# Order and pacing of the indirect gathers on the GpSimd queue, for both the gate/up phase and the down phase

A Trainium2 kernel in raw Bass, reviewed for correctness before it was run.

## The reference

~~~python
import numpy as np
import jax
import jax.numpy as jnp
def _softmax(x, axis=-1):
    return jax.nn.softmax(x, axis=axis)
def _gelu(x):
    return jax.nn.gelu(x, approximate=True)
def _silu(x):
    return jax.nn.silu(x)
def _sigmoid(x):
    return jax.nn.sigmoid(x)
def _layernorm(x, axis=-1, eps=1e-05):
    m = jnp.mean(x, axis=axis, keepdims=True)
    v = jnp.var(x, axis=axis, keepdims=True)
    return (x - m) / jnp.sqrt(v + eps)
def _scatter_add(tgt, idx, src, axis=0):
    return tgt.at[idx].add(src)
def _segment_sum(src, seg, n):
    return jax.ops.segment_sum(src, seg, n)
kernel_name = 'mk_cond_resid_d2_seqx_r8_4ebedf'
def setup_inputs(seed: int=0):
    np.random.seed(seed)
    _w = jnp.asarray
    def _rec_inputs():
        import jax
        import jax.numpy as jnp
        _rk = jax.random.key(seed)
        x = 7.22e-05 + 1 * jax.random.normal(jax.random.fold_in(_rk, 1), (64, 32, 512), jnp.float32)
        _lenS = 32 - jax.random.randint(jax.random.fold_in(_rk, 7), (64,), 0, max(1, 32 // 4) + 1, jnp.int32)
        _lenS2 = 32 - jax.random.randint(jax.random.fold_in(_rk, 8), (64,), 0, max(1, 32 // 4) + 1, jnp.int32)
        itok_B_2_6 = jax.random.randint(jax.random.fold_in(_rk, 11), (64,), 2, 7, jnp.int32)
        itok_B_0_15 = jax.random.randint(jax.random.fold_in(_rk, 12), (64,), 0, 16, jnp.int32)
        return (x, itok_B_2_6, itok_B_0_15)
    x, itok_B_2_6, itok_B_0_15 = _rec_inputs()
    def _L0_cond_setup():
        import jax, jax.numpy as jnp
        import numpy as np
        B, N, H, F = (4, 64, 512, 1376)
        L, R, RANK = (1, 16, 16)
        SCALE = 0.5
        key = jax.random.key(seed)
        ks = jax.random.split(key, 12)
        nrm = lambda k, shape, fan: jax.random.normal(k, shape, jnp.float32) * fan ** (-0.5)
        inp = {'x': jax.random.normal(ks[0], (B, N, H), jnp.float32), 'W_gate': nrm(ks[1], (F, H), H), 'W_up': nrm(ks[2], (F, H), H), 'W_down': nrm(ks[3], (H, F), F), 'A_gate': nrm(ks[4], (L, R, RANK, H), H), 'B_gate': nrm(ks[5], (L, R, F, RANK), RANK), 'A_up': nrm(ks[6], (L, R, RANK, H), H), 'B_up': nrm(ks[7], (L, R, F, RANK), RANK), 'A_down': nrm(ks[8], (L, R, RANK, F), F), 'B_down': nrm(ks[9], (L, R, H, RANK), RANK), 'lora_indices': jax.random.randint(ks[10], (B,), 0, R), 'layer_idx': 0}
        return inp
    _L0_cond_all = _L0_cond_setup()
    _L0_cond_in = {k: v for k, v in _L0_cond_all.items() if k in ('W_gate', 'W_up', 'W_down', 'A_gate', 'B_gate', 'A_up', 'B_up', 'A_down', 'B_down')}
    del _L0_cond_all
    def _L1_cond_setup():
        import jax, jax.numpy as jnp
        import numpy as np
        B, C, T = (64, 32, 512)
        S, D = (16, 32)
        key = jax.random.key(seed)
        k1, k2, k3 = jax.random.split(key, 3)
        x = jax.random.normal(k1, (B, C, T), dtype=jnp.float32)
        condition = jax.random.randint(k2, (B,), 0, S, dtype=jnp.int64)
        bound = float(np.sqrt(6.0 / C))
        weights = jax.random.uniform(k3, (S, C, D), dtype=jnp.float32, minval=-bound, maxval=bound)
        return {'x': x, 'condition': condition, 'weights': weights}
    _L1_cond_all = _L1_cond_setup()
    _L1_cond_in = {k: v for k, v in _L1_cond_all.items() if k in ('weights',)}
    del _L1_cond_all
    return {'x': x, 'itok_B_2_6': itok_B_2_6, 'itok_B_0_15': itok_B_0_15, 'L0_cond_W_gate': _L0_cond_in['W_gate'], 'L0_cond_W_up': _L0_cond_in['W_up'], 'L0_cond_W_down': _L0_cond_in['W_down'], 'L0_cond_A_gate': _L0_cond_in['A_gate'], 'L0_cond_B_gate': _L0_cond_in['B_gate'], 'L0_cond_A_up': _L0_cond_in['A_up'], 'L0_cond_B_up': _L0_cond_in['B_up'], 'L0_cond_A_down': _L0_cond_in['A_down'], 'L0_cond_B_down': _L0_cond_in['B_down'], 'L1_cond_weights': _L1_cond_in['weights']}
def reference(x, itok_B_2_6, itok_B_0_15, L0_cond_W_gate, L0_cond_W_up, L0_cond_W_down, L0_cond_A_gate, L0_cond_B_gate, L0_cond_A_up, L0_cond_B_up, L0_cond_A_down, L0_cond_B_down, L1_cond_weights):
    import jax
    import jax.numpy as jnp
    def _L0_cond_ref(x, W_gate, W_up, W_down, A_gate, B_gate, A_up, B_up, A_down, B_down, lora_indices, layer_idx):
        import jax, jax.numpy as jnp
        import numpy as np
        B, N, H, F = (4, 64, 512, 1376)
        L, R, RANK = (1, 16, 16)
        SCALE = 0.5
        def lora_add(base, inp, A, B):
            Ab = A[layer_idx][lora_indices]
            Bb = B[layer_idx][lora_indices]
            t = jnp.einsum('bri,bni->bnr', Ab, inp)
            return base + jnp.einsum('bor,bnr->bno', Bb, t) * SCALE
        gate = lora_add(jnp.einsum('bnh,fh->bnf', x, W_gate), x, A_gate, B_gate)
        up = lora_add(jnp.einsum('bnh,fh->bnf', x, W_up), x, A_up, B_up)
        act = jax.nn.silu(gate) * up
        down = lora_add(jnp.einsum('bnf,hf->bnh', act, W_down), act, A_down, B_down)
        return down
    def _L1_cond_ref(x, condition, weights):
        import jax, jax.numpy as jnp
        import numpy as np
        B, C, T = (64, 32, 512)
        S, D = (16, 32)
        W = weights[condition]
        return jnp.einsum('bct,bcd->bdt', x, W)
    x = x + _L0_cond_ref(x, L0_cond_W_gate, L0_cond_W_up, L0_cond_W_down, L0_cond_A_gate, L0_cond_B_gate, L0_cond_A_up, L0_cond_B_up, L0_cond_A_down, L0_cond_B_down, itok_B_2_6, 0)
    x = x + _L1_cond_ref(x, itok_B_0_15, L1_cond_weights)
    return x
_drawn_inputs = setup_inputs
def setup_inputs(seed=0):
    import zlib
    import numpy as np
    out = dict(_drawn_inputs(seed))
    spreads = {}
    factors = {}
    for name, (base, spread) in spreads.items():
        noise = np.random.default_rng([zlib.crc32(name.encode()), seed]).standard_normal(out[name].shape)
        drawn = base * np.exp(spread * noise) if base else spread * noise
        out[name] = jnp.asarray(drawn.astype(out[name].dtype))
    for name, factor in factors.items():
        out[name] = (out[name] * factor).astype(out[name].dtype)
    return out
~~~

## The kernel before

This version passed the check below.

Parts that the change does not touch are left out, as marked.

~~~python
from contextlib import ExitStack
import concourse.bass as bass
from concourse import mybir
F32 = mybir.dt.float32
F32R = mybir.dt.float32r
I32 = mybir.dt.int32
ALU = mybir.AluOpType
ACT = mybir.ActivationFunctionType
P = 128
SEQS, CH, H = 64, 32, 512
F = 1376
ADAPTERS, RANK = 16, 16
LORA_SCALE = 0.5
TILE_SEQS = P // CH
TILES = SEQS // TILE_SEQS
PAIRS = TILES // 2
KH = H // P
RR = TILE_SEQS * RANK
BLOCK = 32
SECTIONS = [(0, 352), (352, 512), (864, 512)]
NS = len(SECTIONS)
UNITS = [(s, t) for s in range(NS) for t in range(2)]
NU = len(UNITS)
TC = 2 * RR
S0 = SECTIONS[0][1]
W0 = TC + S0 + TC
CHUNKS = [(c, min(P, F - c)) for c in range(0, F, P)]
NC = len(CHUNKS)
LAST = CHUNKS[-1][1]
A_GU = KH * 2 * RANK
A_DN = NC * RANK
WD = RR + H + RR
HALF = (RR + H) // 2
PIECE = 512
SLOTS = 5
SETS = 3
COLS = 2 * TILE_SEQS + 3
PIECES = [(m, s, k) for s in range(NS) for m in ("gate", "up") for k in range(KH)]
GU_PIECES = len(PIECES)
PIECES += [("down", c, 0) for c in range(NC)]
def pieces_to(m, s, k):
    return PIECES.index((m, s, k)) + 1
def build(nc, x, xT, w_gate, w_up, w_down, a_gu_rows, a_dn_rows, b_rows0, b_rows1, b_rows2, b_dn_rows, mix_rows,
          which, low, out):
    b_gu_rows = [b_rows0, b_rows1, b_rows2]
    actT_dram = nc.dram_tensor("actT_dram", (TILES, F, P), F32, kind="Internal").ap()
    with ExitStack() as ctx:
        def sb(name, shape, dt=F32, stack=None):
            return (stack or ctx).enter_context(nc.sbuf_tensor(name, shape, dt))
        def sem(name):
            return ctx.enter_context(nc.semaphore(name))
# ... lines 52 to 77 left out
        with ExitStack() as first_half:
            w_hi, w_lo = {}, {}
            for s, (_, n) in enumerate(SECTIONS):
                for m in ("gate", "up"):
                    cols = W0 if m == "gate" and s == 0 else n
                    w_hi[m, s] = sb(f"w_{m}_hi{s}", [P, KH, cols], F32R, first_half)
                    w_lo[m, s] = sb(f"w_{m}_lo{s}", [P, KH, cols], F32R, first_half)
# ... lines 85 to 102 left out
        banks = [ctx.enter_context(nc.psum_tensor(f"bank{i}", [P, 512], F32)) for i in range(8)]
# ... lines 104 to 114 left out
        b_landed = by_tile("b_landed")
        spilled = [sem(f"spilled{s}") for s in range(NS)]
        actT_landed = by_tile("actT_landed")
        x_landed = by_tile("x_landed")
# ... lines 119 to 126 left out
        w_hi_ready = sem("w_hi_ready")
        w_ready = sem("w_ready")
        x_first_hi_ready = sem("x_first_hi_ready")
        x_first_ready = sem("x_first_ready")
# ... lines 131 to 140 left out
        silu_ready = sem("silu_ready")
        act_ready = sem("act_ready")
        act_turned = sem("act_turned")
        t_done = by_tile("t_done")
# ... lines 145 to 163 left out
        out_ready = sem("out_ready")
        down_done = sem("down_done")
        down_lora_done = sem("down_lora_done")
        mix_done = sem("mix_done")
        def reached(engine, semaphore, value):
            if not isinstance(value, int) or value > 0:
                engine.wait_ge(semaphore, value)
        def nth(step, m, e):
            return step * (m // 2 + 1) if isinstance(m, int) else step // 2 * (m + 2 - e)
        def w_block(w, m, s):
            return w[m, s][:, :, :]
        def bank_set(pr, k):
            return SETS if isinstance(pr, int) and (pr, k) == (0, SETS) else k % SETS
        def own_cols(m, s):
            return slice(TC, TC + S0) if m == "gate" and s == 0 else slice(0, SECTIONS[s][1])
        def a_cols(t):
            return slice(0, TC) if t == 0 else slice(TC + S0, W0)
        def a_part(w, t):
            return w_block(w, "gate", 0)[:, :, a_cols(t)].rearrange("p k (q c) -> p q k c", q=TILE_SEQS)
        def gate_at(s, t):
            return TC if s == 0 and t == 0 else 0
        def t_at(t):
            return slice(0, TC) if t == 0 else slice(S0, S0 + TC)
        def slot_view(n):
            m, at, k = PIECES[n]
            if m == "down":
                rows_, i = CHUNKS[at][1], at % SLOTS
# ... lines 191 to 194 left out
        def wd_a(w, e):
            c = slice(0, RR) if e == 0 else slice(RR + H, WD)
            return w[:, :, c].rearrange("p c (q r) -> p q c r", q=TILE_SEQS)
        def down_halves(e):
# ... lines 199 to 201 left out
        def last_halves():
            return [(half, *down_halves(1)[half]) for half in (1, 0)]
        def td_at(e):
            return ps_down[0][0][:, 0:RR] if e == 0 else ps_down[1][1][:, H - HALF:HALF]
        block = ctx.enter_context(nc.Block())
        @block.sync
        def _(sp):
# ... lines 209 to 211 left out
            def load_gate_up(n0, n1):
                for n in range(n0, n1):
                    m, s, k = PIECES[n]
                    c0, cols = SECTIONS[s]
                    src = {"gate": w_gate, "up": w_up}[m][:, KH * c0 + k * cols:KH * c0 + (k + 1) * cols]
                    sp.dma_start(slot_view(n)[0], src).then_inc(gu_landed[n], 16)
            def load_down(c0, c1):
                for c in range(c0, c1):
                    if c >= SLOTS:
                        sp.wait_ge(w_ready, GU_PIECES + c - SLOTS + 1)
                    f0, rows_ = CHUNKS[c]
                    sp.dma_start(slot_view(GU_PIECES + c)[0], w_down[f0:f0 + rows_, :])\
                        .then_inc(wd_landed[c % SLOTS], 16)
            def spill(pr, s):
                c0, n = SECTIONS[s]
                sp.wait_ge(act_turned, NU * pr + 2 * s + 2)
                for q in range(TILE_SEQS):
                    at = (q % 2) * 2 * BLOCK
                    sp.dma_start(
# ... lines 231 to 233 left out
                        .then_inc(spilled[s], 16)
            def pair(pr, first=False, last=False, down=()):
                if not last:
                    load_xT(pr + 1, 0)
                    load_xT(pr + 1, 1)
                if not first:
                    spill(pr - 1, 2)
                for s in range(2):
                    for c0, c1 in down[s:s + 1]:
                        load_down(c0, c1)
                    if last and s == 1:
                        sp.wait_ge(w_ready, len(PIECES))
                        load_actT(0, 0)
                    spill(pr, s)
            def load_actT(m, e):
                for s in range(NS):
                    sp.wait_ge(spilled[s], 64 * (m // 2 + 1) if isinstance(m, int) else 64 * PAIRS)
                reached(sp, actT_ready, m - 1)
                reached(sp, down_done, m - 2)
                sp.dma_start(
                    actT_raw[e][:, 0:(NC - 1) * P].rearrange("p (c n) -> p c n", n=P),
                    actT_dram[bass.ds(m, 1), 0:(NC - 1) * P, :].rearrange("o (c p) n -> p (o c) n", p=P))\
                    .then_inc(actT_landed[e], 16)
                sp.dma_start(
                    actT_raw[e][0:LAST, (NC - 1) * P:NC * P],
                    actT_dram[bass.ds(m, 1), (NC - 1) * P:F, :].rearrange("o p n -> p (o n)"))\
                    .then_inc(actT_landed[e], 16)
            def load_x(m, e):
                reached(sp, out_ready, m - 1)
                sp.dma_start(x_sb[e][:, :], x[bass.ds(m * P, P), :]).then_inc(x_landed[e], 16)
            def store(m, e):
                sp.wait_ge(out_ready, m + 1)
                sp.dma_start(out[bass.ds(m * P, P), :], out_sb[e][:, :]).then_inc(stored[e], 16)
            sp.dma_start(xT_raw[0][:, 0:P], xT[0:P, 0:P]).then_inc(x_first_landed, 16)
            load_gate_up(0, 1)
            sp.dma_start(xT_raw[0][:, P:KH * P], xT[0:P, P:KH * P]).then_inc(xT_landed[0], 16)
            load_gate_up(1, 2 * KH)
            load_xT(0, 1)
            load_gate_up(2 * KH, GU_PIECES)
            pair(0, first=True, down=[(0, SLOTS)])
            pair(1, down=[(SLOTS, SLOTS + 3), (SLOTS + 3, NC)])
            for pr in range(2, PAIRS - 1):
                pair(pr)
            pair(PAIRS - 1, last=True)
            sp.wait_ge(wide_done, 1)
            load_x(0, 0)
            load_actT(1, 1)
            load_x(1, 1)
            spill(PAIRS - 1, 2)
            load_actT(2, 0)
            load_actT(3, 1)
            store(0, 0)
            load_x(2, 0)
            for j in range(1, TILES // 2 - 1):
                load_actT(2 * j + 2, 0)
                store(2 * j - 1, 1)
                load_x(2 * j + 1, 1)
                load_actT(2 * j + 3, 1)
                store(2 * j, 0)
                load_x(2 * j + 2, 0)
            store(TILES - 3, 1)
            load_x(TILES - 1, 1)
            store(TILES - 2, 0)
            for i, (_, cols, _) in enumerate(last_halves()):
                sp.wait_ge(out_ready, TILES + i)
                sp.dma_start(out[(TILES - 1) * P:TILES * P, cols], out_sb[1][:, cols]).then_inc(stored[1], 16)
            sp.wait_ge(stored[0], 16 * (TILES // 2))
            sp.wait_ge(stored[1], 16 * (TILES // 2 + 1))
        @block.gpsimd
        def _(pool):
            def gather(dst, src, tile, col):
                return pool.indirect_dma_start(
                    dst, None, src, bass.IndirectOffsetOnAxis(ap=rows[:, tile, col:col + 1], axis=0))
            def gather_a(pr, t):
                reached(pool, a_ready[t], pr)
                for q in range(TILE_SEQS):
                    gather(a_raw[t][:, q, :], a_gu_rows, 2 * pr + t, q).then_inc(a_landed[t], 16)
            def gather_b(pr, s, t):
                n = SECTIONS[s][1]
                reached(pool, b_ready[t], NS * pr + s)
                gather(b_raw[t][:, 0:2 * n], b_gu_rows[s], 2 * pr + t, TILE_SEQS).then_inc(b_landed[t], 16)
            def pair(pr, first=False, last=False):
                if first:
                    gather_b(pr, 1, 0)
                if not last:
                    gather_a(pr + 1, 0)
                if first:
                    gather_b(pr, 1, 1)
                if not last:
                    gather_a(pr + 1, 1)
                for s in range(2 if first else 1, NS):
                    gather_b(pr, s, 0)
                    gather_b(pr, s, 1)
                if not last:
                    gather_b(pr + 1, 0, 0)
                    gather_b(pr + 1, 0, 1)
            def gather_a_dn(m):
                reached(pool, a_dn_ready, m - 1)
                for q in range(TILE_SEQS):
                    gather(a_dn_raw[m % 2][:, q, :], a_dn_rows, m, TILE_SEQS + 1 + q).then_inc(a_dn_landed[m % 2], 16)
            def gather_b_dn(m):
                reached(pool, b_dn_ready, m - 1)
                gather(b_dn_raw[m % 2][:, :], b_dn_rows, m, 2 * TILE_SEQS + 1).then_inc(b_dn_landed[m % 2], 16)
            def gather_mix(m):
                reached(pool, mix_ready, m - 1)
                gather(mix_raw[m % 2][:, :], mix_rows, m, 2 * TILE_SEQS + 2).then_inc(mix_landed[m % 2], 16)
            pool.wait_ge(rows_ready, 1)
            gather_a(0, 0)
            gather_b(0, 0, 0)
            gather_a(0, 1)
            gather_b(0, 0, 1)
            for pr in range(PAIRS):
                pair(pr, first=pr == 0, last=pr == PAIRS - 1)
            gather_mix(0)
            pool.wait_ge(w_ready, len(PIECES))
            gather_a_dn(0)
            pool.wait_ge(wide_done, 1)
            gather_a_dn(1)
            gather_b_dn(0)
            for m in range(2, TILES):
                gather_a_dn(m)
                gather_b_dn(m - 1)
                gather_mix(m - 1)
            gather_b_dn(TILES - 1)
            gather_mix(TILES - 1)
        @block.scalar
        def _(sc):
            def hi(dst, src):
                return nc.scalar.activation(dst, src, ACT.Copy)
            def split_x(pr, t):
                sc.wait_ge(xT_landed[t], 16 * (pr + 1))
                reached(sc, xT_used[t], pr)
                hi(xT_hi[t][:, :], xT_raw[t][:, :]).then_inc(xT_hi_ready[t], 1)
            def split_a(pr, t):
                sc.wait_ge(a_landed[t], 16 * TILE_SEQS * (pr + 1))
                reached(sc, t_done[t], pr)
                hi(a_part(w_hi, t), a_raw[t][:, :, :].rearrange("p q (k c) -> p q k c", k=KH))\
                    .then_inc(a_hi_ready[t], 1)
            def split_b(pr, s, t):
                n = SECTIONS[s][1]
                sc.wait_ge(b_landed[t], 16 * (NS * pr + s + 1))
                reached(sc, section_done[t], NS * pr + s)
                hi(b_gu[t][:, 0:2 * n], b_raw[t][:, 0:2 * n]).then_inc(b_hi_ready[t], 1)
            def split_weights(n0, n1):
                for n in range(n0, n1):
                    raw, to = slot_view(n)
                    if n < GU_PIECES:
                        sc.wait_ge(gu_landed[n], 16)
                    else:
                        c = n - GU_PIECES
                        if c == 0:
                            sc.wait_ge(w_ready, GU_PIECES)
                        sc.wait_ge(wd_landed[c % SLOTS], 16 * (c // SLOTS + 1))
                    hi(to("hi"), raw).then_inc(w_hi_ready, 1)
            def split_t(pr, t):
                sc.wait_ge(t_turned, 2 * pr + t + 1)
                reached(sc, section_done[t], NS * pr)
                hi(tT_hi[t][:, :, :], tT_raw[:, :, :]).then_inc(tT_hi_ready[t], 1)
            def silu(pr, k):
                s, t = UNITS[k]
                n = SECTIONS[s][1]
                at = gate_at(s, t)
                sc.wait_ge(section_done[t], NS * pr + s + 1)
                reached(sc, act_turned, NU * pr + k - 1)
                nc.scalar.activation(act[k % 2][:, 0:n], ps_gate[bank_set(pr, k)][:, at:at + n], ACT.Silu)\
                    .then_inc(silu_ready, 1)
            def pair(pr, last=False, down=()):
                split_t(pr, 0)
                silu(pr - 1, 5)
                split_b(pr, 0, 1)
                split_t(pr, 1)
                for k in range(2):
                    silu(pr, k)
                    split_b(pr, 1, k)
                    for n0, n1 in down[k:k + 1]:
                        split_weights(n0, n1)
                if not last:
                    split_a(pr + 1, 0)
                    split_a(pr + 1, 1)
                for k in range(2, 4):
                    silu(pr, k)
                    split_b(pr, 2, k - 2)
                    for n0, n1 in down[k:k + 1]:
                        split_weights(n0, n1)
                    if not last:
                        split_x(pr + 1, k - 2)
                if not last:
                    silu(pr, 4)
                    split_b(pr + 1, 0, 0)
            sc.dma_start(which_sb[:, :, :], which).then_inc(which_landed, 16)
            sc.dma_start(low_rows[:, :], low).then_inc(low_landed, 16)
            sc.wait_ge(x_first_landed, 16)
# ... lines 426 to 454 left out
            d = GU_PIECES
            pair(1, down=[(d, d + 3), (d + 3, d + 6), (d + 6, d + 9), (d + 9, d + 11)])
            for pr in range(2, PAIRS - 1):
                pair(pr)
            pair(PAIRS - 1, last=True)
            def split_a_dn(m, e):
                sc.wait_ge(a_dn_landed[e], nth(64, m, e))
                reached(sc, down_done, m - 1)
                hi(wd_a(wd_hi, e), a_dn_raw[e].rearrange("p q (c r) -> p q c r", c=NC)).then_inc(a_dn_hi_ready, 1)
            def split_actT(m, e):
                sc.wait_ge(actT_landed[e], nth(32, m, e))
                reached(sc, down_done, m - 1)
                hi(actT_hi[e][:, 0:NC - 1, :], actT_raw[e][:, 0:(NC - 1) * P].rearrange("p (c n) -> p c n", n=P))
                hi(actT_hi[e][0:LAST, NC - 1, :], actT_raw[e][0:LAST, (NC - 1) * P:NC * P]).then_inc(actT_hi_ready, 1)
# ... lines 469 to 475 left out
            def split_h(m, e):
                reached(sc, mix_done, 2 * m)
                for half, (cols, _) in enumerate(down_halves(e)):
                    sc.wait_ge(h_summed, 2 * m + half + 1)
                    hi(h_hi[:, cols], x_sb[e][:, cols]).then_inc(h_hi_ready, 1)
            def split_b_dn(m, e):
# ... lines 482 to 489 left out
            split_actT(0, 0)
            silu(PAIRS - 1, 4)
            split_a_dn(1, 1)
            silu(PAIRS - 1, 5)
            split_actT(1, 1)
            split_b_dn(0, 0)
# ... lines 496 to 526 left out
        def _(ve):
# ... lines 528 to 541 left out
            def split_b(pr, s, t):
                n = SECTIONS[s][1]
                ve.wait_ge(b_hi_ready[t], NS * pr + s + 1)
                low_or_minus_high(b_gu[t][:, 0:2 * n], b_raw[t][:, 0:2 * n]).then_inc(b_ready[t], 1)
            def split_weights(n0, n1):
                for n in range(n0, n1):
                    raw, to = slot_view(n)
                    ve.wait_ge(w_hi_ready, n + 1)
                    lo(to("lo"), raw, to("hi")).then_inc(w_ready, 1)
            def mask_t(pr, t):
                ve.wait_ge(t_done[t], pr + 1)
                if t == 0:
                    reached(ve, tT_ready[1], pr)
                else:
                    ve.wait_ge(tT_ready[0], pr + 1)
                by_seq = ps_gate[t][:, t_at(t)].rearrange("p (q g o r) -> p q g o r", q=TILE_SEQS, g=2, o=1)
# ... lines 558 to 567 left out
            def gating(pr, k):
                s, t = UNITS[k]
                n = SECTIONS[s][1]
                ve.wait_ge(silu_ready, NU * pr + k + 1)
                nc.vector.tensor_tensor(act[k % 2][:, 0:n], act[k % 2][:, 0:n], ps_up[bank_set(pr, k)][:, 0:n], ALU.mult)\
                    .then_inc(act_ready, 1)
                reached(ve, spilled[s], 64 * pr)
                ve.wait_ge(act_ready, NU * pr + k + 1)
                nc.vector.transpose(staging[s][:, :, t, :], act[k % 2][:, 0:n].rearrange("p (j c) -> p j c", c=BLOCK))\
                    .then_inc(act_turned, 1)
            def pair(pr, last=False, down=()):
                mask_t(pr, 0)
                split_t(pr, 0)
# ... lines 581 to 584 left out
                for k in range(2):
                    gating(pr, k)
                    split_b(pr, 1, k)
                    for n0, n1 in down[k:k + 1]:
                        split_weights(n0, n1)
                if not last:
                    split_a(pr + 1, 0)
                    split_a(pr + 1, 1)
                for k in range(2, 4):
                    gating(pr, k)
                    split_b(pr, 2, k - 2)
                    for n0, n1 in down[k:k + 1]:
                        split_weights(n0, n1)
                    if not last:
                        split_x(pr + 1, k - 2)
                if not last:
                    gating(pr, 4)
                    split_b(pr + 1, 0, 0)
# ... lines 603 to 606 left out
            for q in range(TILE_SEQS):
                for half, scale in enumerate((-LORA_SCALE, LORA_SCALE)):
                    c = (2 * q + half) * RANK
                    last = nc.vector.memset(mask[q * CH:(q + 1) * CH, c:c + RANK], scale)
            last.then_inc(mask_ready, 1)
# ... lines 612 to 654 left out
            d = GU_PIECES
            pair(1, down=[(d, d + 3), (d + 3, d + 6), (d + 6, d + 9), (d + 9, d + 11)])
            for pr in range(2, PAIRS - 1):
                pair(pr)
            pair(PAIRS - 1, last=True)
            def split_a_dn(m, e):
                ve.wait_ge(a_dn_hi_ready, m + 1)
# ... lines 662 to 672 left out
            def mask_td(m, e):
                ve.wait_ge(down_done, m + 1)
                nc.vector.tensor_tensor(
                    t_dn[:, :].rearrange("p (q o r) -> p q o r", q=TILE_SEQS, o=2),
# ... lines 677 to 688 left out
            def residual_h(m, e):
                ve.wait_ge(x_landed[e], nth(16, m, e))
                for half, (cols, at) in enumerate(down_halves(e)):
                    ve.wait_ge(down_lora_done, 2 * m + half + 1)
                    nc.vector.tensor_tensor(x_sb[e][:, cols], x_sb[e][:, cols],
                                            ps_down[e][half][:, at:at + cols.stop - cols.start],
                                            ALU.add).then_inc(h_summed, 1)
                for half, (cols, at) in enumerate(down_halves(e)):
                    ve.wait_ge(h_hi_ready, 2 * m + half + 1)
                    lo(h_lo[:, cols], x_sb[e][:, cols], h_hi[:, cols]).then_inc(h_ready, 1)
            def residual_out(m, e):
                ve.wait_ge(mix_done, 2 * (m + 1))
                if isinstance(m, int):
                    reached(ve, stored[e], 16 * (m // 2))
                else:
                    ve.wait_ge(stored[e], 8 * (m - e))
                nc.vector.tensor_tensor(out_sb[e][:, :], x_sb[e][:, :], ps_mix[:, 0:H], ALU.add).then_inc(out_ready, 1)
            def down(m, e, first=False, last=False):
                if not first:
                    mask_td(m - 1, 1 - e)
                    split_mix(m - 1, 1 - e)
                if not last:
                    split_a_dn(m + 1, 1 - e)
                if not first:
                    residual_h(m - 1, 1 - e)
                if not last:
                    split_actT(m + 1, 1 - e)
                else:
                    mask_td(m, e)
                split_b_dn(m, e)
                if not first:
                    residual_out(m - 1, 1 - e)
            split_a_dn(0, 0)
            split_actT(0, 0)
            gating(PAIRS - 1, 4)
            split_a_dn(1, 1)
            gating(PAIRS - 1, 5)
            split_actT(1, 1)
            split_b_dn(0, 0)
# ... lines 728 to 743 left out
            ve.wait_ge(x_landed[e], nth(16, m, e))
            for i, (half, cols, at) in enumerate(last_halves()):
                ve.wait_ge(down_lora_done, 2 * m + i + 1)
                nc.vector.tensor_tensor(x_sb[e][:, cols], x_sb[e][:, cols],
                                        ps_down[e][half][:, at:at + cols.stop - cols.start],
                                        ALU.add).then_inc(h_ready, 1)
            ve.wait_ge(stored[e], 16 * (m // 2))
            for i, (half, cols, _) in enumerate(last_halves()):
                ve.wait_ge(mix_done, 2 * m + i + 1)
                nc.vector.tensor_tensor(out_sb[e][:, cols], x_sb[e][:, cols],
                                        last_mix[half][:, 0:cols.stop - cols.start], ALU.add).then_inc(out_ready, 1)
        @block.tensor
        def _(pe):
            def products(out_, s, t, m, cols, first, stops, wait=None, by_slice=False):
                for k in range(KH):
                    if wait is not None:
                        pe.wait_ge(w_ready, wait(k))
                    if by_slice and k == 1:
                        pe.wait_ge(xT_ready[t], 1)
                    x_hi, x_lo = (x_[t][:, k * P:(k + 1) * P] for x_ in (xT_hi, xT_lo))
                    hi, lo = (w_block(w, m, s)[:, k, cols] for w in (w_hi, w_lo))
                    pe.matmul(out_, x_hi, hi, start=(first and k == 0), stop=False)
                    pe.matmul(out_, x_hi, lo, start=False, stop=False)
                    last = pe.matmul(out_, x_lo, hi, start=False, stop=(stops and k == KH - 1))
                return last
            def base(pr, k, ramp=False, bare=False, final=False, between=None):
                s, t = UNITS[k]
                n = SECTIONS[s][1]
                first = ramp and k == 0
                if first:
                    pe.wait_ge(x_first_ready, 1)
                elif s == 0:
                    pe.wait_ge(xT_ready[t], pr + 1)
                    if not bare:
                        pe.wait_ge(a_ready[t], pr + 1)
                if bank_set(pr, k) < SETS:
                    reached(pe, act_ready, NU * pr + k - 2)
                cols = own_cols("gate", s)
                at = gate_at(s, t)
                if s == 0 and not bare:
                    cols = slice(0, TC + S0) if t == 0 else slice(TC, W0)
                    at = 0
                gate = products(ps_gate[bank_set(pr, k)][:, at:at + cols.stop - cols.start], s, t, "gate", cols, True,
                                not bare, (lambda i: pieces_to("gate", s, i)) if ramp and t == 0 else None, first)
                if s == 0 and not bare:
                    gate.then_inc(t_done[t], 1)
                if between is not None:
                    between()
                up = products(ps_up[bank_set(pr, k)][:, 0:n], s, t, "up", slice(0, n), True, True,
                              (lambda i: pieces_to("up", s, i)) if ramp and t == 0 else None)
                if final:
                    up.then_inc(wide_done, 1)
                if s == NS - 1:
                    up.then_inc(xT_used[t], 1)
            def t_alone(t):
                pe.wait_ge(a_ready[t], 1)
                products(ps_gate[t][:, t_at(t)], 0, t, "gate", a_cols(t), False, True).then_inc(t_done[t], 1)
            def lora(pr, k):
                s, t = UNITS[k]
                n = SECTIONS[s][1]
                pe.wait_ge(b_ready[t], NS * pr + s + 1)
                if s == 0:
                    pe.wait_ge(tT_ready[t], pr + 1)
                at = gate_at(s, t)
                for g, out_ in enumerate((ps_gate[bank_set(pr, k)][:, at:at + n], ps_up[bank_set(pr, k)][:, 0:n])):
                    b = b_gu[t][:, g * n:(g + 1) * n]
                    pe.matmul(out_, tT_hi[t][:, g, :], b, start=False, stop=False, skip_group_check=True)
                    last = pe.matmul(out_, tT_lo[t][:, g, :], b, start=False, stop=True, skip_group_check=True)
                last.then_inc(section_done[t], 1)
            def pair(pr, final=False):
                base(pr, 0)
                lora(pr - 1, 5)
                for k in range(1, NU):
                    base(pr, k, final=final and k == 3)
                    lora(pr, k - 1)
# ... lines 819 to 831 left out
            lora(0, 4)
            for pr in range(1, PAIRS - 1):
                pair(pr)
            pair(PAIRS - 1, final=True)
            lora(PAIRS - 1, 5)
            def down_chunks(m, e, c0, c1):
                for c in range(c0, c1):
                    n = CHUNKS[c][1]
                    for a, w in ((actT_hi, wd_hi), (actT_hi, wd_lo), (actT_lo, wd_hi)):
                        for half in range(2):
                            at = RR * e + half * HALF
                            last = pe.matmul(ps_down[e][half][:, 0:HALF], a[e][0:n, c, :], w[0:n, c, at:at + HALF],
                                             start=(c == 0 and a is actT_hi and w is wd_hi),
                                             stop=(c == NC - 1 and a is actT_lo))
                return last
            def down_lora(m, e):
                pe.wait_ge(tdT_ready, m + 1)
                pe.wait_ge(b_dn_ready, m + 1)
                for half, (cols, at) in enumerate(down_halves(e)):
                    out_ = ps_down[e][half][:, at:at + cols.stop - cols.start]
                    for td in (tdT_hi, tdT_lo):
                        last = pe.matmul(out_, td[:, :], b_dn[:, cols], start=False, stop=(td is tdT_lo),
                                         skip_group_check=True)
                    last.then_inc(down_lora_done, 1)
            def mix_products(out_, cols):
                pe.matmul(out_, mix_hi[:, :], h_hi[:, cols], start=True, stop=False)
                pe.matmul(out_, mix_lo[:, :], h_hi[:, cols], start=False, stop=False)
                return pe.matmul(out_, mix_hi[:, :], h_lo[:, cols], start=False, stop=True)
            def mix(m):
                pe.wait_ge(mix_ready, m + 1)
                pe.wait_ge(h_ready, 2 * m + 2)
                mix_products(ps_mix[:, 0:H], slice(0, H)).then_inc(mix_done, 2)
            def down_half(m, e, half, c0, c1):
                at = RR * e + half * HALF
                for c in range(c0, c1):
                    n = CHUNKS[c][1]
                    for a, w in ((actT_hi, wd_hi), (actT_hi, wd_lo), (actT_lo, wd_hi)):
                        last = pe.matmul(ps_down[e][half][:, 0:HALF], a[e][0:n, c, :], w[0:n, c, at:at + HALF],
                                         start=(c == 0 and a is actT_hi and w is wd_hi),
                                         stop=(c == NC - 1 and a is actT_lo))
                return last
            def down_lora_half(m, e, half):
                cols, at = down_halves(e)[half]
                out_ = ps_down[e][half][:, at:at + cols.stop - cols.start]
                pe.wait_ge(tdT_ready, m + 1)
                pe.wait_ge(b_dn_ready, m + 1)
                pe.matmul(out_, tdT_hi[:, :], b_dn[:, cols], start=False, stop=False, skip_group_check=True)
                pe.matmul(out_, tdT_lo[:, :], b_dn[:, cols], start=False, stop=True, skip_group_check=True)\
                  .then_inc(down_lora_done, 1)
            def mix_half(m, half, cols, i):
                pe.wait_ge(h_ready, 2 * m + i + 1)
                pe.matmul(last_mix[half][:, 0:cols.stop - cols.start], last_mix_w[:, :], x_sb[1][:, cols],
                          start=True, stop=True).then_inc(mix_done, 1)
            def last_down(m, e):
# ... lines 886 to 889 left out
                down_lora(m - 1, 1 - e)
                down_half(m, e, 1, 7, NC).then_inc(down_done, 1)
                down_half(m, e, 0, 0, 3)
                pe.wait_ge(out_ready, m - 1)
# ... lines 894 to 899 left out
                pe.wait_ge(out_ready, m)
                for i, (half, cols, _) in enumerate(last_halves()):
                    mix_half(m, half, cols, i)
            def down(m, e, first=False):
                pe.wait_ge(a_dn_ready, m + 1)
                pe.wait_ge(actT_ready, m + 1)
                reached(pe, h_ready, 2 * (m - 1))
                down_chunks(m, e, 0, 3)
                if not first:
                    down_lora(m - 1, 1 - e)
                down_chunks(m, e, 3, 7)
                if not first:
                    reached(pe, out_ready, m - 1)
                    mix(m - 1)
                down_chunks(m, e, 7, NC).then_inc(down_done, 1)
            down(0, 0, first=True)
            pe.wait_ge(act_ready, NU * PAIRS)
            down(1, 1)
            for j in range(1, TILES // 2 - 1):
# ... lines 919 to 922 left out
def kernel(x, itok_B_2_6, itok_B_0_15, L0_cond_W_gate, L0_cond_W_up, L0_cond_W_down, L0_cond_A_gate,
# ... lines 924 to 941 left out
    interleaved = np.array([[8 * pr + 4 * (q // 2) + 2 * (q % 2) + t for q in range(TILE_SEQS)]
                            for pr in range(PAIRS) for t in range(2)])
    adapter = np.asarray(itok_B_2_6).astype(np.int32, copy=False)
    cond = np.asarray(itok_B_0_15).astype(np.int32, copy=False)
    first, then = adapter[interleaved], adapter.reshape(TILES, TILE_SEQS)
    def by_lane(v):
        return v.repeat(CH, axis=1).T[:, :, None]
    p = np.arange(P, dtype=np.int32)
    mult = np.tile(np.array(([P] * TILE_SEQS + [RANK]) * 2 + [CH], np.int32), (P, 1))
    lane = np.stack(([p] * TILE_SEQS + [p % RANK]) * 2 + [p % CH], axis=1)
    which = np.concatenate([
        np.concatenate([
            np.broadcast_to(first, (P, TILES, TILE_SEQS)), by_lane(first),
            np.broadcast_to(then, (P, TILES, TILE_SEQS)), by_lane(then),
            by_lane(cond.reshape(TILES, TILE_SEQS)),
# ... lines 957 to 974 left out
    }
    nc = bacc.Bacc("TRN2", target_bir_lowering=False, num_devices=1, dynamic_dma_scratch_size=4096)
    arrays = {f"in_{k}": np.ascontiguousarray(v) for k, v in arrays.items()}
    args = [nc.dram_tensor(k, v.shape, mybir.dt.from_np(v.dtype), kind="ExternalInput").ap()
            for k, v in arrays.items()]
    out = nc.dram_tensor("out", (SEQS * CH, H), F32, kind="ExternalOutput").ap()
# ... lines 981 to 984 left out
~~~

## The change

The change spreads the adapter-row gathers more evenly over the GpSimd queue. A tile's four A gathers are split into two halves and placed between the B gathers, and tile 0 of a pair is fetched one pair earlier than before. The first down-projection A gather moves into the same interleaved pattern, so its data is there when the wide phase ends. The waits that protect reused buffers are moved or added to match the new order.

~~~diff
--- before.py
+++ after.py
@@ -303,35 +303,46 @@
         def _(pool):
             def gather(dst, src, tile, col):
                 return pool.indirect_dma_start(
                     dst, None, src, bass.IndirectOffsetOnAxis(ap=rows[:, tile, col:col + 1], axis=0))
-            def gather_a(pr, t):
+            def gather_a(pr, t, q0=0, q1=TILE_SEQS):
                 reached(pool, a_ready[t], pr)
-                for q in range(TILE_SEQS):
+                for q in range(q0, q1):
                     gather(a_raw[t][:, q, :], a_gu_rows, 2 * pr + t, q).then_inc(a_landed[t], 16)
             def gather_b(pr, s, t):
                 n = SECTIONS[s][1]
                 reached(pool, b_ready[t], NS * pr + s)
                 gather(b_raw[t][:, 0:2 * n], b_gu_rows[s], 2 * pr + t, TILE_SEQS).then_inc(b_landed[t], 16)
-            def pair(pr, first=False, last=False):
-                if first:
-                    gather_b(pr, 1, 0)
-                if not last:
-                    gather_a(pr + 1, 0)
-                if first:
-                    gather_b(pr, 1, 1)
-                if not last:
-                    gather_a(pr + 1, 1)
-                for s in range(2 if first else 1, NS):
-                    gather_b(pr, s, 0)
-                    gather_b(pr, s, 1)
-                if not last:
-                    gather_b(pr + 1, 0, 0)
-                    gather_b(pr + 1, 0, 1)
-            def gather_a_dn(m):
+            def gather_a_dn(m, q0=0, q1=TILE_SEQS):
                 reached(pool, a_dn_ready, m - 1)
-                for q in range(TILE_SEQS):
+                for q in range(q0, q1):
                     gather(a_dn_raw[m % 2][:, q, :], a_dn_rows, m, TILE_SEQS + 1 + q).then_inc(a_dn_landed[m % 2], 16)
+            def half_of_a(pr, t, half):
+                q0, q1 = 2 * half, 2 * half + 2
+                if pr < PAIRS:
+                    gather_a(pr, t, q0, q1)
+                elif t == 0:
+                    gather_a_dn(0, q0, q1)
+            def first_pair():
+                gather_b(0, 1, 0)
+                gather_a(1, 0)
+                gather_b(0, 1, 1)
+                gather_a(1, 1)
+                for t in range(2):
+                    gather_b(0, 2, t)
+                for t in range(2):
+                    gather_b(1, 0, t)
+                    half_of_a(2, 0, t)
+            def pair(pr):
+                for t in range(2):
+                    gather_b(pr, 1, t)
+                    half_of_a(pr + 1, 1, t)
+                for t in range(2):
+                    gather_b(pr, 2, t)
+                if pr + 1 < PAIRS:
+                    for t in range(2):
+                        gather_b(pr + 1, 0, t)
+                        half_of_a(pr + 2, 0, t)
             def gather_b_dn(m):
                 reached(pool, b_dn_ready, m - 1)
                 gather(b_dn_raw[m % 2][:, :], b_dn_rows, m, 2 * TILE_SEQS + 1).then_inc(b_dn_landed[m % 2], 16)
             def gather_mix(m):
@@ -341,18 +352,21 @@
             gather_a(0, 0)
             gather_b(0, 0, 0)
             gather_a(0, 1)
             gather_b(0, 0, 1)
-            for pr in range(PAIRS):
-                pair(pr, first=pr == 0, last=pr == PAIRS - 1)
+            first_pair()
+            pool.wait_ge(w_ready, len(PIECES))
+            for pr in range(1, PAIRS):
+                pair(pr)
             gather_mix(0)
-            pool.wait_ge(w_ready, len(PIECES))
-            gather_a_dn(0)
             pool.wait_ge(wide_done, 1)
             gather_a_dn(1)
             gather_b_dn(0)
+            pool.wait_ge(act_ready, NU * PAIRS)
             for m in range(2, TILES):
                 gather_a_dn(m)
+                if m == 2:
+                    pool.wait_ge(down_done, 1)
                 gather_b_dn(m - 1)
                 gather_mix(m - 1)
             gather_b_dn(TILES - 1)
             gather_mix(TILES - 1)
~~~

## The check

The check is the build for the chip, then a run in the instruction-level simulator with its race detector on. The run must end, and the outputs must be finite and agree with the reference within bounds. The ways it can end:

A. it passes
B. a data race: two accesses to the same memory (SBUF, PSUM or DRAM) that nothing orders, a PSUM bank conflict among them
C. a semaphore race: a wait that different increments can meet, or an increment or clear that is not ordered with a wait and can change what the wait sees
D. deadlock or hang: instructions wait on each other for ever, whether the build finds the cycle, the simulator stops, or the run times out
E. NaN or inf turns up in an output or on the way
F. wrong values: finite, but they differ from the reference by more than the check allows
G. a read of memory that was never written or still holds another tile's data, or an access out of bounds
H. the build refuses the kernel: no space, an operand or instruction that the hardware rules do not allow, or a check of the builder such as low-precision accumulation
I. the chip stops the program with an error

## The review, before the run

**Halves and indices.** The signature is `half_of_a(pr, t, half)`. Calls such as `half_of_a(pr + 1, 1, t)` therefore fix the tile and use the loop variable as the half.
- `first_pair` issues A(1,0), A(1,1) and both halves of A(2,0).
- `pair(pr)` issues both halves of A(pr+1,1), then both halves of A(pr+2,0).
- `pair(6)` reaches pr+2 = 8 and issues `gather_a_dn(0, 0, 2)` and `(0, 2, 4)`. `pair(7)` falls through `half_of_a(8, 1, t)` with nothing.

Every A and B block is gathered once, in increasing order per buffer. Each A tile still adds 64 to `a_landed[t]`, matching `16 * TILE_SEQS * (pr + 1)`.

**Reuse of `a_raw` and `b_raw`.** Each half repeats `reached(pool, a_ready[t], pr)`, and `gather_b` keeps its `b_ready[t]` wait. No buffer is refilled before both splits have read it. An increment for the next pair is issued only after the previous landing wait has passed. Safe.

**Early A(2,0) in `first_pair`.** It needs `a_ready[0] >= 2`, which comes from splitting A(1,0). That data was gathered earlier in `first_pair`, so this wait can be met.

**The moved wait: least trusted place.** `pool.wait_ge(w_ready, len(PIECES))` used to stand after all the pair gathers. It now stands between `first_pair()` and `pair(1)`, and it needs w_ready = 24 + 11 = 35.

The only increment shown is in the Vector engine's `split_weights`, once per piece. The 11 down pieces are split in `pair(1, down=[(d, d + 3), (d + 3, d + 6), (d + 6, d + 9), (d + 9, d + 11)])`, on both Scalar and Vector. That call covers all of them, so the omitted ramp cannot hold any. On entry to pair 1, w_ready can be at most 24.

Within pair 1 both engines run `split_b(pr, 1, k)` before `split_weights(n0, n1)` at k = 0. Scalar's `split_b(1, 1, 0)` waits for `b_landed[0] >= 16 * (3 + 1 + 1) = 80`. The tile-0 B gathers issued by then are:

| gather | b_landed[0] |
|---|---|
| (0,0,0) | 16 |
| (0,1,0) | 32 |
| (0,2,0) | 48 |
| (1,0,0) | 64 |

The fifth, `gather_b(1, 1, 0)`, is the first instruction of the pool's `pair(1)`, behind the moved wait. This closes a cycle:
- GpSimd waits for w_ready 35 and sees 24.
- Scalar waits for b_landed[0] 80 and sees 64, so it never converts the first down piece.
- Vector finishes `gating(1, 0)`, then waits for `b_hi_ready[0] >= 5` and sees 4, so w_ready stays at 24.

The other queues cannot break it. Tensor can get as far as `lora(1, 2)`, which needs `b_ready[0] >= 5`. Sync can get as far as `load_down(5, 8)`, whose first wait is w_ready ≥ 25. All engines run their streams in order, so nothing can overtake. The cycle does not depend on timing.

The old order worked because the pool could run ahead through pair 1's B gathers before it asked for w_ready. Putting the wait just before the first `gather_a_dn(0)` half in `pair(6)`, or anywhere after pair 1's B gathers, would protect the buffer without the cycle.

**Later waits.** `act_ready >= 48` follows `gather_a_dn(1)` and `gather_b_dn(0)`, which the last gatings need, so it is satisfiable. `down_done >= 1` needs only tile 0's down inputs, already issued. `gather_a_dn(0)` still follows w_ready 35, as before. These would hold, but the run does not reach them.

**Numerics, shapes, PSUM.** No arithmetic, operand shape or bank use changes. The halves use in-range slices `0:2` and `2:4`. No race shows up before the stop, since the early gathers keep their guards.

Chances: A 2%, B 2%, C 1%, D 92%, E 0.5%, F 1%, G 1%, H 0.3%, I 0.2%.

Forecast: D.

## The result

The version deadlocked.

~~~text
DeadlockException: Deadlock detected!
simulate(): machine quiescent with 45 timeline(s) still parked — deadlock:
  core 0 I-108: parked on SemWait { wait: SyncWait { sync_type: semaphore, id: 158, ant_name: Some("w_ready"), wait_mode: sem_ge_imm, wait_value: Some(25), wait_reg: None }, receive_overhead_ns: 0 }
  core 0 I-1290: parked on SemWait { wait: SyncWait { sync_type: semaphore, id: 136, ant_name: Some("b_landed0"), wait_mode: sem_ge_imm, wait_value: Some(80), wait_reg: None }, receive_overhead_ns: 4 }
  core 0 I-2177: parked on SemWait { wait: SyncWait { sync_type: semaphore, id: 169, ant_name: Some("b_hi_ready0"), wait_mode: sem_ge_imm, wait_value: Some(5), wait_reg: None }, receive_overhead_ns: 7 }
  core 0 I-2179: parked on DeviceAcquire { device: Engine { engine: DVE, component: WAIT_STAGE }, role: OTHER, parts: DeviceParts { mask: 65535, mode: 0 } }
  core 0 I-2181: parked on DeviceAcquire { device: Engine { engine: DVE, component: WAIT_STAGE }, role: OTHER, parts: DeviceParts { mask: 65535, mode: 0 } }
  core 0 I-2183: parked on DeviceAcquire { device: Engine { engine: DVE, component: WAIT_STAGE }, role: OTHER, parts: DeviceParts { mask: 65535, mode: 0 } }
  core 0 I-2185: parked on DeviceAcquire { device: Engine { engine: DVE, component: WAIT_STAGE }, role: OTHER, parts: DeviceParts { mask: 65535, mode: 0 } }
  core 0 I-2187: parked on DeviceAcquire { device: Engine { engine: DVE, component: WAIT_STAGE }, role: OTHER, parts: DeviceParts { mask: 65535, mode: 0 } }
  core 0 I-3455: parked on DeviceAcquire { device: Engine { engine: PE, component: WAIT_STAGE }, role: OTHER, parts: DeviceParts { mask: 65535, mode: 0 } }
  core 0 I-3455: parked on SemWait { wait: SyncWait { sync_type: semaphore, id: 171, ant_name: Some("b_ready0"), wait_mode: sem_ge_imm, wait_value: Some(5), wait_reg: None }, receive_overhead_ns: 29 }
  core 0 I-3456: parked on DeviceAcquire { device: Engine { engine: PE, component: WAIT_STAGE }, role: OTHER, parts: DeviceParts { mask: 65535, mode: 0 } }
  core 0 I-3457: parked on DeviceAcquire { device: Engine { engine: PE, component: WAIT_STAGE }, role: OTHER, parts: DeviceParts { mask: 65535, mode: 0 } }
  core 0 I-3458: parked on DeviceAcquire { device: Engine { engine: PE, component: WAIT_STAGE }, role: OTHER, parts: DeviceParts { mask: 65535, mode: 0 } }
  core 0 I-3460: parked on DeviceAcquire { device: Engine { engine: PE, component: WAIT_STAGE }, role: OTHER, parts: DeviceParts { mask: 65535, mode: 0 } }
[cut]
~~~

## The repair

A later version passed the same check. Against the failing version:

~~~diff
--- before.py
+++ after.py
@@ -315,18 +315,19 @@
             def gather_a_dn(m, q0=0, q1=TILE_SEQS):
                 reached(pool, a_dn_ready, m - 1)
                 for q in range(q0, q1):
                     gather(a_dn_raw[m % 2][:, q, :], a_dn_rows, m, TILE_SEQS + 1 + q).then_inc(a_dn_landed[m % 2], 16)
             def half_of_a(pr, t, half):
                 q0, q1 = 2 * half, 2 * half + 2
                 if pr < PAIRS:
                     gather_a(pr, t, q0, q1)
                 elif t == 0:
+                    pool.wait_ge(w_ready, len(PIECES))
                     gather_a_dn(0, q0, q1)
             def first_pair():
                 gather_b(0, 1, 0)
                 gather_a(1, 0)
                 gather_b(0, 1, 1)
                 gather_a(1, 1)
                 for t in range(2):
                     gather_b(0, 2, t)
                 for t in range(2):
@@ -348,19 +349,18 @@
             def gather_mix(m):
                 reached(pool, mix_ready, m - 1)
                 gather(mix_raw[m % 2][:, :], mix_rows, m, 2 * TILE_SEQS + 2).then_inc(mix_landed[m % 2], 16)
             pool.wait_ge(rows_ready, 1)
             gather_a(0, 0)
             gather_b(0, 0, 0)
             gather_a(0, 1)
             gather_b(0, 0, 1)
             first_pair()
-            pool.wait_ge(w_ready, len(PIECES))
             for pr in range(1, PAIRS):
                 pair(pr)
             gather_mix(0)
             pool.wait_ge(wide_done, 1)
             gather_a_dn(1)
             gather_b_dn(0)
             pool.wait_ge(act_ready, NU * PAIRS)
             for m in range(2, TILES):
                 gather_a_dn(m)
~~~

## Which parts matter

Each of these was run through the same check:

- only the part of the repair at lines 324 to 324 (from `gather_a_dn(0, q0, q1)`) of the failing version: deadlocked, as before
- only the part of the repair at lines 357 to 357 (from `pool.wait_ge(w_ready, len(PIECES))`) of the failing version: passed the check

## Why

The fault is the place of `pool.wait_ge(w_ready, len(PIECES))`. The change put it between `first_pair()` and the loop that calls `pair(pr)` from 1. The value is 24 gate/up pieces plus 11 down pieces, so 35.

Code order on each queue:
- **GpSimd:** `first_pair()`, the wait for 35, then `gather_b(1, 1, 0)` as the first gather of `pair(1)`.
- **Scalar:** in pair 1, `split_b(1, 1, 0)` stands before `split_weights(d, d + 3)`.
- **Vector:** in pair 1, `split_b(1, 1, 0)` likewise stands before `split_weights(d, d + 3)`. Its `lo(...)` raises `w_ready`.

The 11 down pieces are split inside pair 1, by the `down` list of `pair(1, down=...)`. `w_ready` therefore stands at 24 at most when pair 1 begins. The tile-0 B gathers issued by then are (0,0), (0,1), (0,2) and (1,0), which bring `b_landed[0]` to 64.

Scalar's `split_b(1, 1, 0)` asks for 16 × (3 + 1 + 1) = 80. The missing 16 belong to the gather behind the GpSimd wait. GpSimd waits for Vector's increments, Vector waits for Scalar's `b_hi_ready[0]`, and Scalar waits for that gather. None can move, whatever the timing.

The report agrees:
- `b_landed0` at 80 is Scalar.
- `b_hi_ready0` at 5 is Vector, 3 + 1 + 1.
- `b_ready0` at 5 is Tensor in `lora(1, 2)`.
- `w_ready` at 25 is Sync in `load_down`, where c = 5 gives 24 + 5 − 5 + 1. It also shows that `w_ready` had not passed 24.

GpSimd's own wait for 35 is not in the printed part, which is cut. It follows from the code. Tensor and Sync are victims and not links of the cycle.

The old order had the same wait after the last `pair`. There the queue could issue pair 1's B gathers first.

The repair has two parts. Removing the wait after `first_pair()` is the cure: that part alone passed. It takes the edge from GpSimd to `w_ready` out of the cycle. It does not merely quiet the report.

The added wait before `gather_a_dn(0, q0, q1)` is not needed to end the deadlock. Alone it deadlocked, because the early wait was still there. It is not needed for the check either.

The code suggests why the wait can be absent. The two halves of `gather_a_dn(0)` come in `pair(6)`, each after `gather_b(7, 0, t)`. That gather waits for `b_ready[t] >= 21`, which is Vector's `split_b(6, 2, t)`. Vector issues it long after pair 1's `split_weights`, so all 35 increments lie behind it already. The added line states this order openly and can be met at that point.

The passing run of the single part kept the split A gathers, the new order, and the `act_ready` and `down_done` waits. Those have nothing to do with this failure.

Not settled: the allocations are among the omitted lines, so which memory the `w_ready` wait guards for `a_dn_raw` cannot be read here.

## On a chip

The fault would very likely hang a chip too: the cycle consists of semaphore waits in in-order instruction streams and depends on no timing. This rests on the code and on the Trainium skill, "Debugging Trainium Hangs", which names an unsatisfiable set of semaphore waits as a cause of kernel hangs; no chip run is shown.

## The review in hindsight

The review was right in both cause and letter. The deciding step was to compare the moved wait's value with where the increments are issued: 35 needed, 24 reachable, the other 11 behind `split_b(1, 1, 0)`. It then counted `b_landed[0]` to 64 against 80. Its predictions for all four of the other engines match the parked waits: 80, 5, `b_ready[0]` at 5, and `w_ready` at 25.

One question was left unasked. It said of a wait placed before `gather_a_dn(0)` that it "would protect the buffer", without asking whether the order already held. The wait for `b_ready[t] >= 21` in `gather_b(7, 0, t)` implies it, and the run that only removed the early wait passed.

A small slip: it names `gather_b_dn(0)` among the things that "the last gatings need". In Vector's shown order only `split_a_dn(0, 0)` and `split_a_dn(1, 1)` stand before the last gatings among the down-phase gathers, and `split_b_dn(0, 0)` comes after them. Neither point changes the forecast.

## What to carry to other kernels

When a wait is moved earlier on an in-order queue, list the instructions that now stand behind it. Then find the increments that bring its semaphore to the value, and ask whether their engine first needs any of those instructions, directly or through another engine. Check also whether another wait, which stands on the same queue before the instruction to be guarded, already implies the moved one: here `b_ready[t] >= 21` in `gather_b(7, 0, t)` implies it and the run without it passed, so the early wait gave `gather_a_dn(0)` no order that it lacked, and closed a cycle.
